# A change to a kernel

A Trainium2 kernel in raw Bass. Each change is traced through the code before it is run; then its result is given, and at the end why.

## The inputs

From the reference program:

~~~python
kernel_name = 'mk_macaron_d1_jaxref_r8_110c62'
~~~

The reference program's inputs, by name, type and shape:

~~~text
L0_attn_hidden_states: float32 [1, 2048, 128]
L0_attn_Wq: float32 [128, 128]
L0_attn_Wk: float32 [128, 128]
L0_attn_Wv: float32 [128, 128]
L0_attn_Wg: float32 [128, 128]
L0_attn_Wo: float32 [128, 128]
L0_attn_sk_w1: float32 [128, 16]
L0_attn_sk_w2: float32 [16, 256]
L0_attn_sk_b2: float32 [256]
L0_attn_sv_w1: float32 [128, 16]
L0_attn_sv_w2: float32 [16, 256]
L0_attn_sv_b2: float32 [256]
L0_attn_gnorm_w: float32 [32]
L0_ffn_shared_gate: float32 [256, 128]
L0_ffn_shared_up: float32 [256, 128]
L0_ffn_shared_down: float32 [128, 256]
L0_ffn_gate_w: float32 [8, 128, 256]
L0_ffn_up_w: float32 [8, 128, 256]
L0_ffn_down_w: float32 [8, 256, 128]
L0_ffn_router_w: float32 [8, 128]
L0_ffn_routing_bias: float32 [8]
~~~

## The kernel

This version passes the check below. Parts that the changes do not touch are left out, as marked.

~~~python
from contextlib import ExitStack
import numpy as np
import concourse.bass as bass
from concourse import mybir
ALU = mybir.AluOpType
ACT = mybir.ActivationFunctionType
F32 = mybir.dt.float32
F16 = mybir.dt.float16
BF16 = mybir.dt.bfloat16
U32 = mybir.dt.uint32
AX_X = mybir.AxisListType.X
P = 128
T = 2048
D = 128
NC = T // P
GT = 4
NG = NC // GT
GW = GT * P
ER = 8
E = ER + 1
I = 256
IH = I // P
EW = 3 * I
H = 4
DK = D // H
M = 64
LOW = 16
HM = H * M
EPS = 1e-5
CLAMP = 32.0
SLOT_ROWS = 6 * LOW + 2
STACK = 3 * DK
STACK_AT = H * STACK + 2 * DK
XS = 64.0
WS = 64.0
HS = 16.0
WF = 3
SPF = NG * E
FIRST = ([(0, g) for g in range(NG)] + [(e, g) for e in range(1, E) for g in (0, 1)]
         + [(e, 2) for e in range(1, E)] + [(e, 3) for e in range(1, E)])
LAST = [max(s for s in range(SPF) if FIRST[s][1] == g) for g in range(NG)]
PREP = [IH * LAST[0] + 6, IH * LAST[0] + 16, IH * LAST[2] + 6]
RING = 4
BY_POOL = 2
C_ID = 0
C_TRI = C_ID + P
C_REST = C_TRI + P
C_LOW = C_REST + P
C_PART = C_LOW + 1
C_HEAD = C_PART + 1
C_IOTA = C_HEAD + H
C_COS = C_IOTA + ER
C_SIN = C_COS + NC * DK // 2
C_END = C_SIN + NC * DK // 2
def by_vector(f, g):
    return 2 if f == 2 or (f, g) in ((0, 0), (1, NG - 1)) else 0
# ... lines 57 to 73 left out
def macaron_kernel(nc, x_in, consts, w_ffn, w_router, router_bias, w_qkvg, w_low, w_slots, w_out, gnorm, out):
    x_d = x_in.rearrange("(g c p) d -> g p c d", p=P, c=GT)
    out_d = out.rearrange("(g c p) d -> g p c d", p=P, c=GT)
    with ExitStack() as ctx:
        def sb(name, shape, dt=F32):
            return ctx.enter_context(nc.sbuf_tensor(name, shape, dt))
        def sem(name):
            return ctx.enter_context(nc.semaphore(name))
# ... lines 82 to 166 left out
        bank = [ctx.enter_context(nc.psum_tensor(f"bank{b}", [P, 512], F32)) for b in range(8)]
# ... lines 168 to 171 left out
        v_ps, g_ps = [bank[6]] * 3 + [bank[1]], [bank[7]] * 4
        state_ps, sum_ps, qk_ps, slots_ps, s_ps, c_ps, vturn_ps, oturn_ps = bank
        q_t_ps = slots_ps[:, 0:P]
        ksum_ps = sum_ps[:, 0:HM]
        qk_t_ps = qk_ps[:, :].bitcast(F16)
        logit_ps, o_ps = s_ps[:, 0:HM], c_ps[:, 0:P]
        vslot_t_ps, proj_ps = vturn_ps[:, 0:HM], vturn_ps[:, HM:2 * HM]
        o_t_ps, y_ps, p_t_ps = oturn_ps[:, 0:P], oturn_ps[:, P:2 * P], oturn_ps[:, HM:2 * HM]
        def stacked(q_block, k_block):
            at, step = q_block * DK, STACK_AT + (k_block - q_block) * DK
            return qk_parts[:, at:at + 2 * step].rearrange("p (a r) -> p a r", a=2)[:, :, 0:H * STACK].rearrange(
                "p a (h r) -> p a h r", h=H)[:, :, :, 0:DK]
# ... lines 184 to 202 left out
        names = ("low_turned low_hi_done low_lo_done v_projected v_copied g_projected gate_silu gate_ready "
                 "projected slots_done clip_done slots_exp rope_parts qk_done "
                 "qk_hi_done qk_lo_done qk_turned qk_t_copied q_t_copied "
                 "s_done vslot_turned vslot_copied sums_done s_mask_done raw_copied state_copied logits_done sums_ln sums_guess "
                 "sums_prod sums_inv sums_added back_done "
                 "blocks_set v_summed "
                 "logit_scaled min_done prob_done prob_summed pinv_done p_turned p_scaled "
                 "a_done a_mask_done o_done o1_done sq_done ss_done o_var_done orstd_done o2_done o3_done o_turned o_copied y_done y_added")
        S = {n: sem(n) for n in names.split()}
# ... lines 212 to 239 left out
        def _(act):
            act.dma_start(wf[:, 0, :], w_ffn[0]).then_inc(experts_loaded[0], 16)
            def split_router():
                act.wait_ge(router_loaded, 32)
                act.activation(wr_hi[:, :], wr[:, :], ACT.Copy, scale=WS).then_inc(wr_hi_done, 1)
            def split_shared():
                act.wait_ge(experts_loaded[0], 16)
                act.activation(w_hi[:, 0, :], wf[:, 0, :], ACT.Copy, scale=WS).then_inc(whi0_done, 1)
            def split_expert(e):
                act.wait_ge(experts_loaded[e], 16)
                act.activation(w_hi[:, e, :], wf[:, e % WF, :], ACT.Copy, scale=WS).then_inc(ehi_done, 1)
            def apply(k, g, first=0, end=None):
                act.wait_ge(shift_done, NG * k + g + 1)
                if NG * k + g >= 2:
                    act.wait_ge(xt_turned, NG * k + g - 1)
                last = GT - by_vector(k, g) if k or g == 0 else GT - BY_POOL
                for c in range(first, last if end is None else end):
                    i = act.activation(xn[:, g % 2, c, :], x[:, g * GT + c, :], ACT.Identity,
                                       bias=shift[:, g, c:c + 1], scale=rstd[:, g, c:c + 1])
                if end is None or end == last:
                    i.then_inc(xn_done, 1)
            def high(k, g):
# ... lines 262 to 282 left out
            def half(s, slot, ih):
                gate_half(s, ih)
                high_half(s, slot, ih)
            def scores(f):
                act.wait_ge(z_done, f + 1)
                act.activation(score[:, :, :], score_z[:, :, :], ACT.Sigmoid).then_inc(score_done, 1)
                act.preload_act_table(ACT.Silu)
# ... lines 290 to 295 left out
            def value_copy(g):
                act.wait_ge(S["v_projected"], g + 1)
                act.activation(v_all[:, g * GT:(g + 1) * GT, :], v_ps[g][:, :].rearrange("p (c d) -> p c d", d=D), ACT.Copy,
                               scale=1.0 / (XS * WS)).then_inc(S["v_copied"], 1)
            def gate_silu(g):
                act.wait_ge(S["g_projected"], g + 1)
                act.activation(gate_raw[:, g * GT:(g + 1) * GT, :], g_ps[g][:, :].rearrange("p (c d) -> p c d", d=D), ACT.Silu,
                               scale=1.0 / (XS * WS)).then_inc(S["gate_silu"], 1)
            def first_ffn():
# ... lines 305 to 321 left out
                for u in range(2 * IH, IH * SPF):
                    gate_half(u // IH, u % IH)
                    high_half((u - 1) // IH, (u - 1) // IH % NG, (u - 1) % IH)
                    if u % 4 == 0 and 4 <= u <= 4 * (E - 1):
                        split_expert(u // 4)
                    if u == 5:
                        scores(0)
                    for g in range(NG - 1):
                        if u == PREP[g] + 3:
                            apply(1, g, 0, 2)
                        elif u == PREP[g] + 4:
                            apply(1, g, 2, GT)
                        elif u == PREP[g] + 6:
                            high(1, g)
                        elif u == PREP[g] + 9:
                            low_copy(g)
                        elif u == PREP[g] + 10:
                            value_copy(g)
                        elif u == PREP[g] + 12:
                            gate_silu(g)
                high_half(SPF - 1, NG - 1, 1)
            def second_ffn():
                with act.Fori(1, E) as e:
                    for g in range(NG):
                        s = SPF + NG * e + g
                        gate_half(s, 0)
                        high_half(s - 1, (g - 1) % NG, 1)
                        gate_half(s, 1)
                        high_half(s, g, 0)
                high_half(IH * SPF - 1, NG - 1, 1)
            def slots_exponent(c, p, n):
                act.wait_ge(S["clip_done"], c + 1)
                if n >= 2:
                    act.wait_ge(S["back_done"], c - 1)
                    act.wait_ge(S["sums_added"], c - 1)
                act.activation(slots[:, p, :], clipped[:, p, :], ACT.Exp, scale=1.0 / WS).then_inc(S["slots_exp"], 1)
            def qk_high(c, p, n):
                act.wait_ge(S["qk_done"], c + 1)
                if n >= 1:
                    act.wait_ge(S["qk_turned"], c)
                act.activation(stacked(0, 0), qk[:, p, :].rearrange("p (a h d) -> p a h d", a=2, h=H), ACT.Copy)
                act.activation(stacked(1, 2), qk[:, p, :].rearrange("p (a h d) -> p a h d", a=2, h=H), ACT.Copy).then_inc(S["qk_hi_done"], 1)
            def copy_qk_parts(c, p, n):
                act.wait_ge(S["qk_turned"], c + 1)
                if n >= 2:
                    act.wait_ge(S["s_done"], c - 1)
                act.activation(qk_t[0:STACK, p, :, :], qk_t_ps[0:STACK, :].rearrange("p (a t) -> p a t", a=2 * H), ACT.Copy).then_inc(S["qk_t_copied"], 1)
            def copy_q(c, p, n):
                act.wait_ge(S["qk_turned"], c + 1)
                act.activation(q_t[:, p, :], q_t_ps, ACT.Copy).then_inc(S["q_t_copied"], 1)
            def sums_log(c, p, n):
                act.wait_ge(S["sums_done"], c + 1)
                if n >= 1:
                    act.wait_ge(S["sums_inv"], c)
                act.activation(slot_ln[:, 0:HM], ksum_ps, ACT.Ln)
                act.wait_ge(S["v_summed"], c + 1)
                act.activation(slot_ln[:, HM:2 * HM], v_sums[:, p, :, :].rearrange("p a t -> p (a t)"), ACT.Ln).then_inc(S["sums_ln"], 1)
            def sums_first_inverse(c, p, n):
                act.wait_ge(S["sums_ln"], c + 1)
                act.activation(slot_i0[:, :], slot_ln[:, :], ACT.Exp, scale=-1.0).then_inc(S["sums_guess"], 1)
            def copy_value_slots(c, p, n):
                act.wait_ge(S["vslot_turned"], c + 1)
                act.wait_ge(S["v_summed"], c + 1)
                if n >= 2:
                    act.wait_ge(S["a_done"], c - 1)
                for j in range(2):
                    rows = slice(j * M, (j + 1) * M)
                    i = act.activation(vslot_t[rows, p, :, j, :], vslot_t_ps[rows, :].rearrange("p (a b) -> p a b", a=2), ACT.Copy)
                i.then_inc(S["vslot_copied"], 1)
            def copy_state(c, p, n):
                if n >= 1:
                    act.wait_ge(S["back_done"], c)
                    if n >= 2:
                        act.wait_ge(S["state_copied"], c - 1)
                    act.activation(state_raw[:, :], state_ps[:, 0:HM + 4 * DK], ACT.Copy).then_inc(S["raw_copied"], 1)
            def soft_exp(c, p, n):
                act.wait_ge(S["min_done"], c + 1)
                if n >= 1:
                    act.wait_ge(S["p_turned"], c)
                    act.wait_ge(S["prob_summed"], c)
                for h in range(H):
                    hs = slice(h * M, (h + 1) * M)
                    i = act.activation(prob[:, hs], logit[:, hs], ACT.Exp, scale=-1.0, bias=logit_min[:, h:h + 1])
                i.then_inc(S["prob_done"], 1)
            def o_square(c, p, n):
                act.wait_ge(S["o1_done"], c + 1)
                if n >= 1:
                    act.wait_ge(S["ss_done"], c)
                act.activation(o_sq[:, :], o1[:, :], ACT.Square).then_inc(S["sq_done"], 1)
            def copy_o(c, p, n):
                act.wait_ge(S["o_turned"], c + 1)
                if n >= 1:
                    act.wait_ge(S["y_done"], c)
                act.activation(o_t[:, :], o_t_ps, ACT.Copy).then_inc(S["o_copied"], 1)
            def attn_step(i, n):
                front, mid, last, end = stages(i, n)
                if mid:
                    sums_log(*mid)
                if mid:
                    sums_first_inverse(*mid)
                if front:
                    qk_high(*front)
                if front:
                    copy_state(*front)
                if front:
                    slots_exponent(*front)
                if n == 1:
                    act.preload_act_table(ACT.Silu)
                    gate_silu(3)
                    act.preload_act_table_set("natural_log_exp_and_others")
                if end:
                    copy_o(*end)
                if front:
                    copy_qk_parts(*front)
                if front:
                    copy_value_slots(*front)
                if mid:
                    soft_exp(*mid)
                if last:
                    o_square(*last)
                if front:
                    copy_q(*front)
            act.preload_act_table(ACT.Silu)
            first_ffn()
            gate_silu(2)
            act.preload_act_table_set("natural_log_exp_and_others")
            zero = stages(0, 0)[0]
            qk_high(*zero)
            slots_exponent(*zero)
            apply(1, 3)
            copy_qk_parts(*zero)
            copy_value_slots(*zero)
            high(1, 3)
            copy_q(*zero)
            low_copy(3)
            value_copy(3)
            attention(act, attn_step)
            act.preload_act_table(ACT.Silu)
            fifteen, out14, out15 = stages(NC + 1, NC + 1)[2], stages(NC + 1, NC + 1)[3], stages(NC + 2, NC + 2)[3]
            apply(2, 0)
            copy_o(*out14)
            high(2, 0)
            o_square(*fifteen)
            apply(2, 1)
            copy_o(*out15)
            half(SPF + 0, 0, 0)
            high(2, 1)
            half(SPF + 0, 0, 1)
            apply(2, 2)
            half(SPF + 1, 1, 0)
            high(2, 2)
            apply(2, 3)
            half(SPF + 1, 1, 1)
            high(2, 3)
            half(SPF + 2, 2, 0)
            half(SPF + 2, 2, 1)
            act.preload_act_table(ACT.Sigmoid)
            scores(1)
            half(SPF + 3, 3, 0)
            gate_half(SPF + 3, 1)
            second_ffn()
        @block.gpsimd
        def _(pool):
            def root(dst, src, n):
                if n:
                    pool.wait_ge(rstd_done, n)
                nc.gpsimd.tensor_scalar(var_e[:, 0:dst.shape[1]], src, EPS, None, ALU.add).then_inc(var_done, 1)
                pool.wait_ge(var_done, n + 1)
                nc.gpsimd.tensor_tensor(dst, var_e[:, 0:dst.shape[1]], power[:, 0:dst.shape[1]], ALU.pow).then_inc(rstd_done, 1)
            def tokens(f, first, end):
                for g in range(first, end):
                    pool.wait_ge(mv_done, NG * f + g + 1)
                    if f and g == 0:
                        pool.wait_ge(xn_done, NG * f)
                    root(rstd[:, g, :], mv[:, g, :, 1], NG * f + g)
                    pool.wait_ge(rstd_done, NG * f + g + 1)
                    nc.gpsimd.tensor_tensor(shift[:, g, :], mv[:, g, :, 0], rstd[:, g, :], ALU.mult).then_inc(product_done, 1)
                    pool.wait_ge(product_done, NG * f + g + 1)
                    nc.gpsimd.tensor_tensor(shift[:, g, :], zeros[:, :], shift[:, g, :], ALU.subtract).then_inc(shift_done, 1)
            def apply(g):
                pool.wait_ge(shift_done, g + 1)
                if g >= 2:
                    pool.wait_ge(xt_turned, g - 1)
                for c in range(GT - BY_POOL, GT):
                    i = nc.gpsimd.tensor_scalar(xn[:, g % 2, c, :], x[:, g * GT + c, :], rstd[:, g, c:c + 1], shift[:, g, c:c + 1],
                                                ALU.mult, ALU.add)
                i.then_inc(xn_pool_done, 1)
            def rest_of(s, slot, ih):
                pool.wait_ge(hhi_done, IH * s + ih + 1)
                nc.gpsimd.tensor_tensor(h_lo[:, slot, ih, :], h32[:, (IH * slot + ih) % RING, :], h_hi[:, slot, ih, :],
                                        ALU.subtract).then_inc(hlo_done, 1)
# ... lines 513 to 518 left out
            def route_weights(f):
                pool.wait_ge(route_step, 8 * f + 7)
                if f:
                    pool.wait_ge(added, 2 * SPF)
                nc.gpsimd.tensor_tensor(wts[:, :, 1:E], pick[:, 0, :, :], pick[:, 1, :, :], ALU.add).then_inc(route_step, 1)
            def root_o(c, p, n):
                pool.wait_ge(S["o_var_done"], c + 1)
                if n >= 1:
                    pool.wait_ge(S["o3_done"], c)
                nc.gpsimd.tensor_tensor(o_rstd[:, :], o_var[:, :], power[:, 0:H], ALU.pow).then_inc(S["orstd_done"], 1)
            def scale_low(scaled):
                pool.wait_ge(attn_loaded, 16 * 9)
                nc.gpsimd.tensor_scalar(scaled, wlow[:, :].unsqueeze(1).broadcast_to([P, 3, 2 * LOW]), WS, None,
                                        ALU.mult).then_inc(wscaled, 1)
            def scale_qkvg(scaled):
                pool.wait_ge(wlo_done, 1)
                nc.gpsimd.tensor_scalar(scaled, wqkvg[:, :], WS, None, ALU.mult).then_inc(wscaled, 1)
            def split_high(hi, scaled, n):
                pool.wait_ge(wscaled, n + 1)
                nc.gpsimd.tensor_copy(hi, scaled).then_inc(whi_done, 1)
            def split_low(lo, scaled, hi, n):
                pool.wait_ge(whi_done, n + 1)
                nc.gpsimd.tensor_tensor(lo, scaled, hi, ALU.subtract).then_inc(wlo_done, 1)
            rows = slice(0, SLOT_ROWS)
            def scale_slots():
                pool.wait_ge(wlo_done, 2)
                nc.gpsimd.tensor_scalar(wsc[rows, :], wslots[rows, :], WS, None, ALU.mult).then_inc(wscaled, 1)
            def slots_part():
                pool.wait_ge(whi_done, 3)
                pool.wait_ge(consts_loaded, 16)
                nc.gpsimd.tensor_scalar(wslots[rows, :], wslots_hi[rows, :], cst[rows, C_PART:C_PART + 1], None, ALU.mult)
            def slots_low():
                nc.gpsimd.tensor_scalar(wsc[rows, :], wsc[rows, :], cst[rows, C_LOW:C_LOW + 1], None,
                                        ALU.mult).then_inc(wscaled, 1)
            def slots_stack():
                pool.wait_ge(wscaled, 4)
                nc.gpsimd.tensor_tensor(wslots_st[rows, :], wsc[rows, :], wslots[rows, :], ALU.add).then_inc(wlo_done, 1)
# ... lines 556 to 572 left out
            def ident_half():
                pool.wait_ge(ident_loaded, 16)
                nc.gpsimd.tensor_copy(ident16[:, :], ident).then_inc(ones_set, 1)
            def gates_of(g):
                pool.wait_ge(S["gate_silu"], g + 1)
                for c in range(g * GT, (g + 1) * GT):
                    i = nc.gpsimd.tensor_tensor(gates[:, c, :], gate_raw[:, c, :], gn[:, :], ALU.mult)
                i.then_inc(S["gate_ready"], 1)
# ... lines 581 to 652 left out
            def qk_low(c, p, n):
                pool.wait_ge(S["qk_hi_done"], c + 1)
                pool.wait_ge(S["qk_done"], c + 1)
                nc.gpsimd.tensor_tensor(stacked(2, 1), qk[:, p, :].rearrange("p (a h d) -> p a h d", a=2, h=H),
                                        stacked(0, 0), ALU.subtract).then_inc(S["qk_lo_done"], 1)
            def gate_o(c, p, n):
                pool.wait_ge(S["o1_done"], c + 1)
                if n >= 1:
                    pool.wait_ge(S["o3_done"], c)
                nc.gpsimd.tensor_tensor(o2[:, :], o1[:, :], gates[:, c, :], ALU.mult).then_inc(S["o2_done"], 1)
            def attn_step(i, n):
                front, mid, last, end = stages(i, n)
                if front:
                    rope_add(*front)
# ... lines 667 to 672 left out
                if n == 1:
                    gates_of(3)
                    pool.wait_ge(S["gate_ready"], NG)
                if last:
                    gate_o(*last)
            def before():
                tokens(2, 0, 1)
# ... lines 680 to 683 left out
            tokens(1, 3, NG)
            zero = stages(0, 0)[0]
            rope_add(*zero)
            qk_low(*zero)
            gates_of(2)
            attention(pool, attn_step, before)
# ... lines 690 to 697 left out
        def _(dve):
            def split_router():
                dve.wait_ge(wr_hi_done, 1)
                nc.vector.scalar_tensor_tensor(wr_lo[:, :], wr[:, :], WS, wr_hi[:, :], ALU.mult, ALU.subtract).then_inc(wr_split, 1)
            def split_shared():
                dve.wait_ge(whi0_done, 1)
                nc.vector.scalar_tensor_tensor(w_lo[:, 0, :], wf[:, 0, :], WS, w_hi[:, 0, :], ALU.mult, ALU.subtract).then_inc(wlo0_done, 1)
            def split_expert(e):
                dve.wait_ge(ehi_done, e)
                nc.vector.scalar_tensor_tensor(w_lo[:, e, :], wf[:, e % WF, :], WS, w_hi[:, e, :], ALU.mult, ALU.subtract).then_inc(elo_done, 1)
# ... lines 708 to 724 left out
            def moments(f, g):
                spread(f, g, 0, GT)
                gather(f, g)
            def apply(f, g):
                dve.wait_ge(rstd_done, NG * f + g + 1)
                if NG * f + g >= 2:
                    dve.wait_ge(xt_turned, NG * f + g - 1)
                for c in range(GT - by_vector(f, g), GT):
                    i = nc.vector.tensor_scalar(xn[:, g % 2, c, :], x[:, g * GT + c, :], mv[:, g, c, 0:1], rstd[:, g, c:c + 1],
                                                ALU.subtract, ALU.mult)
                i.then_inc(xn_last_done, 1)
            def low_part(f, g):
                dve.wait_ge(xt_hi_done, NG * f + g + 1)
                nc.vector.scalar_tensor_tensor(xt_lo[:, g * GW:(g + 1) * GW], xt_ps[f][g][:, :], XS,
                                               xt_hi[:, g * GW:(g + 1) * GW], ALU.mult,
                                               ALU.subtract).then_inc(xt_lo_done, 1)
# ... lines 741 to 746 left out
            def routed(f, n):
                dve.wait_ge(route_step, 8 * f + n)
            def route_best(f):
                dve.wait_ge(score_done, f + 1)
                for c in range(NC):
                    i = nc.vector.max(top[:, c, :], score[:, c, :])
                i.then_inc(route_step, 1)
# ... lines 754 to 759 left out
            def route_sum(f):
                routed(f, 2)
                nc.vector.tensor_copy(top_af[:, :, :], top_at[:, :, 0:2])
                nc.vector.tensor_tensor(top_sum[:, :], top[:, :, 0], top[:, :, 1], ALU.add).then_inc(route_step, 1)
            def route_inverse(f):
                routed(f, 3)
                nc.vector.reciprocal(top_inv[:, :], top_sum[:, :]).then_inc(route_step, 1)
            def route_share(f):
                routed(f, 4)
                nc.vector.scalar_tensor_tensor(share[:, :, :], top[:, :, 0:2], 0.5 / (WS * HS),
                                               top_inv[:, :].unsqueeze(2).broadcast_to([P, NC, 2]), ALU.mult,
                                               ALU.mult).then_inc(route_step, 1)
# ... lines 772 to 795 left out
            def low_rest(g):
                dve.wait_ge(S["low_hi_done"], g + 1)
                rows = slice(4 * LOW, 6 * LOW)
                nc.vector.scalar_tensor_tensor(low_st[rows, g * GW:(g + 1) * GW], low_ps[g][rows, :], 1.0 / (XS * WS),
                                               low_st[rows, g * GW:(g + 1) * GW], ALU.mult,
                                               ALU.subtract).then_inc(S["low_lo_done"], 1)
# ... lines 802 to 840 left out
                    for g in range(NG - 1):
                        if u == PREP[g]:
                            spread(1, g, 0, 2)
                        elif u == PREP[g] + 1:
                            spread(1, g, 2, GT)
                            gather(1, g)
                        elif u == PREP[g] + 7:
                            low_part(1, g)
                        elif u == PREP[g] + 10:
                            low_rest(g)
                for s in (SPF - 2, SPF - 1):
                    for j in range(2):
                        add_half(s, *FIRST[s], j)
            def second_step(s, e, g, e2):
                for ih in range(IH):
                    hidden(s, g, ih)
                    add_half(s - 2, e if g >= 2 else e2, (g - 2) % NG, ih)
            def second_ffn():
                second_step(SPF + NG, 1, 0, 0)
                route_sum(1)
                route_inverse(1)
                second_step(SPF + NG + 1, 1, 1, 0)
                route_share(1)
                route_pick(1)
                routed(1, 8)
                for g in range(2, NG):
                    second_step(SPF + NG + g, 1, g, 0)
                with dve.Fori(2, E) as e:
                    for g in range(NG):
                        second_step(SPF + NG * e + g, e, g, e - 1)
                for g in (NG - 2, NG - 1):
                    for j in range(2):
                        add_half(SPF + NG * (E - 1) + g, E - 1, g, j)
            def rope_multiply(c, p, n):
                if n >= 1:
                    dve.wait_ge(S["qk_done"], c)
                dve.wait_ge(S["projected"], c + 1)
                half = DK // 2
                src = proj_ps.rearrange("p (a b j) -> p a b j", b=2, j=half)
                dst = rope_s[:, :].rearrange("p (a b j) -> p a b j", b=2, j=half)
                cos = cst[:, bass.ds(C_COS + c * half, half)]
                sin = cst[:, bass.ds(C_SIN + c * half, half)]
                nc.vector.tensor_tensor(rope_c[:, :].rearrange("p (a j) -> p a j", j=half),
                                        proj_ps.rearrange("p (a j) -> p a j", j=half),
                                        cos.unsqueeze(1).broadcast_to([P, 4 * H, half]), ALU.mult)
                nc.vector.tensor_tensor(dst[:, :, 0, :], src[:, :, 1, :],
                                        sin.unsqueeze(1).broadcast_to([P, 2 * H, half]), ALU.mult)
                nc.vector.tensor_tensor(dst[:, :, 1, :], src[:, :, 0, :],
                                        sin.unsqueeze(1).broadcast_to([P, 2 * H, half]), ALU.mult).then_inc(S["rope_parts"], 1)
            def clip_slots(c, p, n):
                dve.wait_ge(S["slots_done"], c + 1)
                if n >= 2:
                    dve.wait_ge(S["slots_exp"], c - 1)
                nc.vector.tensor_scalar(clipped[:, p, :], slots_ps[:, :], CLAMP * WS, -CLAMP * WS, ALU.min,
                                        ALU.max).then_inc(S["clip_done"], 1)
            def mask_s(c, p, n):
                dve.wait_ge(S["s_done"], c + 1)
                if n >= 2:
                    dve.wait_ge(S["logits_done"], c - 1)
                nc.vector.tensor_tensor(s_masked[:, p, :, :], s_ps[:, :].rearrange("p (h t) -> p h t", h=H),
                                        tri.unsqueeze(1).broadcast_to([P, H, P]), ALU.mult).then_inc(S["s_mask_done"], 1)
            def value_sums(c, p, n):
                dve.wait_ge(S["vslot_turned"], c + 1)
                if n >= 2:
                    dve.wait_ge(S["sums_prod"], c - 1)
                if n >= 1:
                    dve.wait_ge(S["v_summed"], c)
                for a in range(2):
                    i = nc.vector.tensor_tensor_scan(v_sums[:, p, a, :], ones32[:, :], vslot_t_ps[:, a * P:(a + 1) * P],
                                                     v_sums[:, 1 - p, a, P - 1:P], ALU.mult, ALU.add)
                i.then_inc(S["v_summed"], 1)
            def sums_product(c, p, n):
                dve.wait_ge(S["sums_guess"], c + 1)
                if n >= 1:
                    dve.wait_ge(S["sums_inv"], c)
                nc.vector.tensor_tensor(slot_zi[:, 0:HM], ksum_ps, slot_i0[:, 0:HM], ALU.mult)
                nc.vector.tensor_tensor(slot_zi[:, HM:2 * HM], v_sums[:, p, :, :].rearrange("p a t -> p (a t)"), slot_i0[:, HM:2 * HM],
                                        ALU.mult).then_inc(S["sums_prod"], 1)
            def sums_inverse(c, p, n):
                dve.wait_ge(S["sums_prod"], c + 1)
                nc.vector.scalar_tensor_tensor(slot_inv[:, p, :], slot_zi[:, :], 2.0, slot_i0[:, :], ALU.subtract,
                                               ALU.mult).then_inc(S["sums_inv"], 1)
            def soft_scale(c, p, n):
                dve.wait_ge(S["logits_done"], c + 1)
                dve.wait_ge(S["sums_inv"], c + 1)
                if n >= 1:
                    dve.wait_ge(S["prob_done"], c)
                nc.vector.scalar_tensor_tensor(logit[:, :], logit_ps, DK ** -0.5, slot_inv[:, p, 0:HM], ALU.mult,
                                               ALU.mult).then_inc(S["logit_scaled"], 1)
            def soft_min(c, p, n):
                dve.wait_ge(S["logit_scaled"], c + 1)
                lv = logit[:, :].rearrange("p (h m) -> p h m", h=H)
                nc.vector.tensor_reduce(logit_min[:, :], lv, AX_X, ALU.min).then_inc(S["min_done"], 1)
            def prob_scale(c, p, n):
                dve.wait_ge(S["p_turned"], c + 1)
                dve.wait_ge(S["sums_inv"], c + 1)
                if n >= 2:
                    dve.wait_ge(S["o_done"], c - 1)
                nc.vector.scalar_tensor_tensor(p_t[:, p, :, :].rearrange("p a t -> p (a t)"), p_t_ps, -1.0, slot_inv[:, p, HM:2 * HM],
                                               ALU.mult, ALU.mult).then_inc(S["p_scaled"], 1)
            def prob_total(c, p, n):
                dve.wait_ge(S["prob_done"], c + 1)
                nc.vector.reduce_sum(prob_sum[:, :], prob[:, :].rearrange("p (h m) -> p h m", h=H), AX_X).then_inc(S["prob_summed"], 1)
            def prob_invert(c, p, n):
                dve.wait_ge(S["prob_summed"], c + 1)
                if n >= 2:
                    dve.wait_ge(S["o1_done"], c - 1)
                nc.vector.reciprocal(prob_inv[:, p, :], prob_sum[:, :]).then_inc(S["pinv_done"], 1)
            def mask_a(c, p, n):
                dve.wait_ge(S["a_done"], c + 1)
                if n >= 1:
                    dve.wait_ge(S["o_done"], c)
                nc.vector.tensor_tensor(a_masked[:, :, :], c_ps[:, :].rearrange("p (h t) -> p h t", h=H),
                                        tri.unsqueeze(1).broadcast_to([P, H, P]), ALU.mult).then_inc(S["a_mask_done"], 1)
            def norm_shares(c, p, n):
                dve.wait_ge(S["o_done"], c + 1)
                dve.wait_ge(S["pinv_done"], c + 1)
                if n >= 1:
                    dve.wait_ge(S["o2_done"], c)
                    dve.wait_ge(S["sq_done"], c)
                nc.vector.tensor_tensor(o1[:, :].rearrange("p (h d) -> p h d", h=H), o_ps.rearrange("p (h d) -> p h d", h=H),
                                        prob_inv[:, p, :].unsqueeze(2).broadcast_to([P, H, DK]), ALU.mult).then_inc(S["o1_done"], 1)
            def norm_squares(c, p, n):
                dve.wait_ge(S["sq_done"], c + 1)
                nc.vector.reduce_sum(o_ss[:, :], o_sq[:, :].rearrange("p (h d) -> p h d", h=H), AX_X).then_inc(S["ss_done"], 1)
            def norm_variance(c, p, n):
                dve.wait_ge(S["ss_done"], c + 1)
                if n >= 1:
                    dve.wait_ge(S["orstd_done"], c)
                nc.vector.tensor_scalar(o_var[:, :], o_ss[:, :], DK * EPS, None, ALU.add).then_inc(S["o_var_done"], 1)
            def norm_apply(c, p, n):
                dve.wait_ge(S["orstd_done"], c + 1)
                dve.wait_ge(S["o2_done"], c + 1)
                if n >= 1:
                    dve.wait_ge(S["o_turned"], c)
                nc.vector.scalar_tensor_tensor(o3[:, :].rearrange("p (h d) -> p h d", h=H), o2[:, :].rearrange("p (h d) -> p h d", h=H),
                                               DK ** 0.5, o_rstd[:, :].unsqueeze(2).broadcast_to([P, H, DK]), ALU.mult,
                                               ALU.mult).then_inc(S["o3_done"], 1)
            def add_y(c, p, n):
                dve.wait_ge(S["y_done"], c + 1)
                nc.vector.tensor_tensor(x[:, c, :], y_ps, x[:, c, :], ALU.add).then_inc(S["y_added"], 1)
            def attn_step(i, n):
                front, mid, last, end = stages(i, n)
                if front:
                    rope_multiply(*front)
                if end:
                    norm_squares(*end)
                if last:
                    prob_total(*last)
                if last:
                    prob_scale(*last)
                if end:
                    norm_variance(*end)
                if front:
                    clip_slots(*front)
                if last:
                    prob_invert(*last)
                if mid:
                    sums_product(*mid)
                if end:
                    norm_apply(*end)
                if mid:
                    sums_inverse(*mid)
                if last:
                    mask_a(*last)
                if mid:
                    soft_scale(*mid)
                if front:
                    value_sums(*front)
                if end:
                    add_y(*end)
                if mid:
                    soft_min(*mid)
                if last:
                    norm_shares(*last)
                if front:
                    mask_s(*front)
            def before():
                moments(2, 0)
            nc.vector.memset(zero16[:, :], 0.0).then_inc(zeros_set, 1)
            nc.vector.memset(wts[:, :, 0:1], 0.5 / (WS * HS)).then_inc(shared_set, 1)
            first_ffn()
            zero = stages(0, 0)[0]
            moments(1, 3)
            clip_slots(*zero)
            rope_multiply(*zero)
            apply(1, 3)
            value_sums(*zero)
            low_part(1, 3)
            mask_s(*zero)
            low_rest(3)
            attention(dve, attn_step, before)
            fifteen, out14, out15 = stages(NC + 1, NC + 1)[2], stages(NC + 1, NC + 1)[3], stages(NC + 2, NC + 2)[3]
            norm_squares(*out14)
            prob_total(*fifteen)
            prob_scale(*fifteen)
            norm_variance(*out14)
            prob_invert(*fifteen)
            apply(2, 0)
            norm_apply(*out14)
            mask_a(*fifteen)
            moments(2, 1)
            add_y(*out14)
            low_part(2, 0)
            norm_shares(*fifteen)
            norm_squares(*out15)
            norm_variance(*out15)
            moments(2, 2)
            apply(2, 1)
            norm_apply(*out15)
            add_y(*out15)
            moments(2, 3)
            hidden(SPF, 0, 0)
            low_part(2, 1)
            apply(2, 2)
            hidden(SPF, 0, 1)
            hidden(SPF + 1, 1, 0)
            apply(2, 3)
            low_part(2, 2)
            hidden(SPF + 1, 1, 1)
            low_part(2, 3)
            add_half(SPF, 0, 0, 0)
            hidden(SPF + 2, 2, 0)
            add_half(SPF, 0, 0, 1)
            hidden(SPF + 2, 2, 1)
            route_z(1)
            add_half(SPF + 1, 0, 1, 0)
            hidden(SPF + 3, 3, 0)
            route_best(1)
            add_half(SPF + 1, 0, 1, 1)
            hidden(SPF + 3, 3, 1)
            route_which(1)
            second_ffn()
        @block.tensor
        def _(pe):
            mm = nc.tensor.matmul
            def turn(k, g):
                n = NG * k + g
                pe.wait_ge(xn_done, n + 1)
                if k == 0 and g:
                    pe.wait_ge(xn_pool_done, g)
                elif by_vector(k, g):
                    pe.wait_ge(xn_last_done, g + 3 if k == 2 else k + 1)
                if k == 2 and g == 0:
                    pe.wait_ge(S["v_summed"], NC)
                    pe.wait_ge(S["vslot_copied"], NC)
                elif k == 2 and g == 3:
                    pe.wait_ge(S["y_added"], NC)
                elif k:
                    pe.wait_ge(xt_lo_done, n)
                    if g == 0:
                        pe.wait_ge(z_done, 1)
                    elif g < 3:
                        pe.wait_ge(S["v_copied"], g)
                    else:
                        pe.wait_ge(added, 2 * SPF)
                elif g >= 2:
                    pe.wait_ge(xt_lo_done, n - 1)
                for c in range(GT):
                    i = nc.tensor.transpose(xt_ps[k][g][:, c * P:(c + 1) * P], xn[:, g % 2, c, :], ident)
                i.then_inc(xt_turned, 1)
# ... lines 1102 to 1113 left out
            def wcols(parts, e, at, n):
                return parts[:, e, at:at + n]
# ... lines 1116 to 1174 left out
            def second_ffn():
# ... lines 1176 to 1181 left out
                for g in (NG - 2, NG - 1):
                    for j in range(2):
                        down_half(SPF + NG * (E - 1) + g, g, E - 1, j)
            def keep_busy(ps, count):
                for _ in range(count):
                    mm(ps[:, 0:HM + 4 * DK], zero16[:, 0:P], zero16[:, :], start=True, stop=True)
            def three(dst, a, b, signal):
                mm(dst, a[0], b[0], start=True, stop=False)
                mm(dst, a[0], b[1], start=False, stop=False)
                mm(dst, a[1], b[0], start=False, stop=True).then_inc(signal, 1)
            def low_project(g):
                ts = slice(g * GW, (g + 1) * GW)
                pe.wait_ge(xt_lo_done, NG + g + 1)
                if g == 0:
                    pe.wait_ge(wlo_done, 2)
                else:
                    pe.wait_ge(S["gate_silu"], g)
                three(low_ps[g], (wlow_hi[:, :, :], wlow_lo[:, :, :]), (xt_hi[:, ts], xt_lo[:, ts]), S["low_turned"])
# ... lines 1200 to 1207 left out
            def value_project(g):
                if g == 3:
                    pe.wait_ge(hmul_done, IH * SPF)
                token_project(g, v_ps[g], 2 * D, S["v_projected"])
            def gate_project(g):
                pe.wait_ge(S["low_lo_done"], g + 1)
                token_project(g, g_ps[g], 3 * D, S["g_projected"])
            def project(c, p, n):
                if n >= 1:
                    pe.wait_ge(S["v_summed"], c)
                    pe.wait_ge(S["vslot_copied"], c)
                else:
                    pe.wait_ge(S["v_copied"], NG - 1)
                three(proj_ps, (xt_hi[:, bass.ds(c * P, P)], xt_lo[:, bass.ds(c * P, P)]),
                      (wqkvg_hi[:, 0:2 * D], wqkvg_lo[:, 0:2 * D]), S["projected"])
            def slot_logits(c, p, n):
# ... lines 1224 to 1230 left out
                mm(slots_ps[:, :], low_st[0:SLOT_ROWS, bass.ds(c * P, P)], wslots_st[0:SLOT_ROWS, :], start=True,
                   stop=True).then_inc(S["slots_done"], 1)
            def turn_qk(c, p, n):
                pe.wait_ge(S["qk_lo_done"], c + 1)
                pe.wait_ge(S["clip_done"], c + 1)
                if n >= 1:
                    pe.wait_ge(S["qk_t_copied"], c)
                nc.tensor.transpose(q_t_ps, qk[:, p, 0:D], ident)
                for a in range(2):
                    for h in range(H):
                        at = a * STACK_AT + h * STACK
                        i = nc.tensor.transpose(qk_t_ps[0:STACK, (a * H + h) * P:(a * H + h + 1) * P], qk_parts[:, at:at + STACK], ident16[:, :])
                i.then_inc(S["qk_turned"], 1)
            def scores(c, p, n):
                pe.wait_ge(S["qk_t_copied"], c + 1)
                if n >= 1:
                    pe.wait_ge(S["logit_scaled"], c)
                else:
                    pe.wait_ge(added, 2 * SPF)
                for h in range(H):
                    i = mm(s_ps[:, h * P:(h + 1) * P], qk_t[0:STACK, p, H + h, :], qk_t[0:STACK, p, h, :], start=True, stop=True)
                i.then_inc(S["s_done"], 1)
            def turn_v(c, p, n):
                pe.wait_ge(S["slots_exp"], c + 1)
                pe.wait_ge(S["rope_parts"], c + 1)
                for a in range(2):
                    i = nc.tensor.transpose(vslot_t_ps[:, a * P:(a + 1) * P], slots[:, p, HM + a * P:HM + (a + 1) * P], ident)
                i.then_inc(S["vslot_turned"], 1)
            def running_sums(c, p, n):
                pe.wait_ge(S["slots_exp"], c + 1)
                if n == 0:
                    pe.wait_ge(S["v_copied"], NG)
                mm(ksum_ps, tri, slots[:, p, 0:HM], start=(n == 0), stop=True, skip_group_check=True).then_inc(S["sums_done"], 1)
# ... lines 1264 to 1269 left out
            def logits_of_chunk(c, p, n):
                pe.wait_ge(S["s_mask_done"], c + 1)
                for h in range(H):
                    hs = slice(h * M, (h + 1) * M)
                    i = mm(logit_ps[:, hs], s_masked[:, p, h, :], slots[:, p, hs], start=(n == 0), stop=True, skip_group_check=True)
                i.then_inc(S["logits_done"], 1)
            def add_sums(c, p, n):
                pe.wait_ge(S["sums_prod"], c + 1)
                mm(ksum_ps, rest, slots[:, p, 0:HM], start=False, stop=True, skip_group_check=True).then_inc(S["sums_added"], 1)
            def add_state(c, p, n):
                if n >= 1:
                    pe.wait_ge(S["raw_copied"], c)
                mm(state_ps[:, 0:HM], qk[:, p, D:2 * D], slots[:, p, 0:HM], start=False, stop=True, skip_group_check=True)
                for a in range(2):
                    i = mm(state_ps[:, HM + a * 2 * DK:HM + (a + 1) * 2 * DK], slots[:, p, HM + a * P:HM + (a + 1) * P],
                           v_all[:, c, a * 2 * DK:(a + 1) * 2 * DK], start=False, stop=True, skip_group_check=True)
                i.then_inc(S["back_done"], 1)
            def turn_p(c, p, n):
                pe.wait_ge(S["prob_done"], c + 1)
                if n >= 1:
                    pe.wait_ge(S["p_scaled"], c)
                else:
                    pe.wait_ge(S["gate_silu"], NG)
                if n >= 2:
                    pe.wait_ge(S["y_added"], c - 1)
                for a in range(2):
                    i = nc.tensor.transpose(p_t_ps[:, a * P:(a + 1) * P], prob[:, a * P:(a + 1) * P], ident)
                i.then_inc(S["p_turned"], 1)
            def weights_a(c, p, n):
                pe.wait_ge(S["p_scaled"], c + 1)
                pe.wait_ge(S["vslot_copied"], c + 1)
                if n >= 1:
                    pe.wait_ge(S["o1_done"], c)
                for a in range(2):
                    for j in range(2):
                        i = mm(c_ps[:, (2 * a + j) * P:(2 * a + j + 1) * P], vslot_t[:, p, a, j, :], p_t[:, p, a, :], start=True, stop=True)
                i.then_inc(S["a_done"], 1)
            def outputs(c, p, n):
                pe.wait_ge(S["a_mask_done"], c + 1)
                for h in range(H):
                    hs = slice(h * DK, (h + 1) * DK)
                    if n >= 1 and h % 2 == 0:
                        pair = slice(h * DK, (h + 2) * DK)
                        mm(o_ps[:, pair], p_t[:, p, h // 2, :], state[:, p, HM + h * DK:HM + (h + 2) * DK],
                           start=True, stop=True, skip_group_check=True)
                    i = mm(o_ps[:, hs], a_masked[:, h, :], v_all[:, c, hs], start=(n == 0), stop=True, skip_group_check=True)
                i.then_inc(S["o_done"], 1)
            def turn_o(c, p, n):
                pe.wait_ge(S["o3_done"], c + 1)
                if n >= 1:
                    pe.wait_ge(S["y_added"], c)
                if n + 1 < NC:
                    pe.wait_ge(S["p_scaled"], c + 2)
                nc.tensor.transpose(o_t_ps, o3[:, :], ident).then_inc(S["o_turned"], 1)
            def out_proj(c, p, n):
                pe.wait_ge(S["o_copied"], c + 1)
                mm(y_ps, o_t[:, :], wo[:, :], start=True, stop=True).then_inc(S["y_done"], 1)
            def attn_step(i, n):
                front, mid, last, end = stages(i, n)
                if front:
                    project(*front)
                if mid:
                    running_sums(*mid)
                if last:
                    turn_p(*last)
                if mid:
                    add_state(*mid)
                if front:
                    slot_logits(*front)
                keep_busy(c_ps, BUSY.get((n, "slot_logits"), 0))
                if mid:
                    logits_of_earlier(*mid)
                if mid:
                    logits_of_chunk(*mid)
                keep_busy(c_ps, BUSY.get((n, "logits_of_chunk"), 0))
                if last:
                    weights_a(*last)
                if mid:
                    add_sums(*mid)
                keep_busy(c_ps, BUSY.get((n, "add_sums"), 0))
                if end:
                    turn_o(*end)
                if front:
                    turn_v(*front)
                keep_busy(c_ps, BUSY.get((n, "turn_v"), 0))
                if front:
                    turn_qk(*front)
                keep_busy(c_ps, BUSY.get((n, "turn_qk"), 0))
                if end:
                    out_proj(*end)
                if last:
                    outputs(*last)
                if front:
                    scores(*front)
                keep_busy(c_ps, BUSY.get((n, "scores"), 0))
            pe.wait_ge(zeros_set, 1)
            keep_busy(bank[0], 20)
            pe.wait_ge(ident_loaded, 16)
            first_ffn()
            pe.wait_ge(hmul_done, IH * SPF)
            mm(state_ps[:, 0:HM + 4 * DK], zero16[:, 0:P], zero16[:, :], start=True, stop=True, skip_group_check=True)
            pe.wait_ge(consts_loaded, 16)
            pe.wait_ge(ones_set, 3)
            zero = stages(0, 0)[0]
            project(*zero)
            slot_logits(*zero)
            keep_busy(qk_ps, 6)
            turn_v(*zero)
            turn_qk(*zero)
            keep_busy(sum_ps, 4)
            turn(1, 3)
            scores(*zero)
            low_project(3)
            value_project(3)
            gate_project(3)
            attention(pe, attn_step)
            fifteen, out14, out15 = stages(NC + 1, NC + 1)[2], stages(NC + 1, NC + 1)[3], stages(NC + 2, NC + 2)[3]
            turn_p(*fifteen)
            weights_a(*fifteen)
            turn(2, 0)
            turn_o(*out14)
            out_proj(*out14)
            outputs(*fifteen)
            unit(SPF, 0, 0, 0, NG * 2 + 1)
            unit(SPF, 0, 0, 1)
            turn_o(*out15)
            turn(2, 1)
            out_proj(*out15)
            unit(SPF + 1, 0, 1, 0, NG * 2 + 2)
            turn(2, 2)
            unit(SPF + 1, 0, 1, 1)
            down_half(SPF, 0, 0, 0)
            turn(2, 3)
            unit(SPF + 2, 0, 2, 0, NG * 2 + 3)
            down_half(SPF, 0, 0, 1)
            unit(SPF + 2, 0, 2, 1)
            down_half(SPF + 1, 1, 0, 0)
            for g in range(NG):
                router(1, g)
            unit(SPF + 3, 0, 3, 0, NG * 2 + 4)
            down_half(SPF + 1, 1, 0, 1)
            unit(SPF + 3, 0, 3, 1)
            second_ffn()
BUSY = {(1, "add_sums"): 5, (1, "logits_of_chunk"): 5, (1, "slot_logits"): 6, (1, "turn_qk"): 5}
def stages(i, n):
    return [(i - late, (n - late) % 2, n - late) if 0 <= n - late < NC else None
            for late in range(4)]
def attention(eng, step, before=None):
    for i in range(1, 4):
        step(i, i)
    with eng.Fori(2, NC // 2) as k:
        step(2 * k, 4)
        step(2 * k + 1, 5)
    if before:
        before()
    step(NC, NC)
def kernel(**inputs):
    import numpy as _np
    import concourse.bacc as _bacc
    from concourse import mybir as _mybir
    from concourse.bass_utils import run_bass_kernel_spmd as _run
    a = {k.replace("L0_", ""): _np.asarray(v) for k, v in inputs.items()}
    gate = _np.concatenate([a["ffn_shared_gate"].T[None], a["ffn_gate_w"]])
    up = _np.concatenate([a["ffn_shared_up"].T[None], a["ffn_up_w"]])
    down = _np.concatenate([a["ffn_shared_down"].T[None], a["ffn_down_w"]])
    down = down.reshape(E, IH, P, D).transpose(0, 2, 1, 3).reshape(E, P, IH * D)
    slots = _np.zeros((P, 2 * HM), _np.float32)
    slots[0:LOW, 0:HM] = a["attn_sk_w2"]
    slots[LOW:2 * LOW, HM:] = a["attn_sv_w2"]
    slots[2 * LOW, 0:HM] = a["attn_sk_b2"]
    slots[2 * LOW, HM:] = a["attn_sv_b2"]
    arrays = {
        "x": a["attn_hidden_states"].reshape(T, D),
        "consts": constants(),
# ... lines 1444 to 1450 left out
        "gnorm": _np.broadcast_to(_np.tile(a["attn_gnorm_w"], H), (P, D)),
# ... lines 1452 to 1454 left out
    args = [nc.dram_tensor(k, v.shape, _mybir.dt.from_np(v.dtype), kind="ExternalInput").ap() for k, v in arrays.items()]
    args.append(nc.dram_tensor("out_dram", (T, D), _mybir.dt.float32, kind="ExternalOutput").ap())
# ... lines 1457 to 1460 left out
~~~

## The check

Each version is built for the chip and then run in the instruction-level simulator with its race detector on. The run must end, and the outputs must be finite and agree with the reference within bounds. A version can fail by a data race, a semaphore race, a deadlock, NaN or inf, wrong values, a read of memory that it has not written, or a refusal by the build. The simulator fills memory that was never written with NaN and refuses most reads of bytes that still belong to an earlier tile.

## Change 1, to the kernel above

~~~diff
--- before.py
+++ after.py
@@ -381,7 +381,6 @@
                 act.activation(slot_i0[:, :], slot_ln[:, :], ACT.Exp, scale=-1.0).then_inc(S["sums_guess"], 1)
             def copy_value_slots(c, p, n):
                 act.wait_ge(S["vslot_turned"], c + 1)
-                act.wait_ge(S["v_summed"], c + 1)
                 if n >= 2:
                     act.wait_ge(S["a_done"], c - 1)
                 for j in range(2):
@@ -429,12 +428,12 @@
                     act.preload_act_table(ACT.Silu)
                     gate_silu(3)
                     act.preload_act_table_set("natural_log_exp_and_others")
+                if front:
+                    copy_value_slots(*front)
+                if front:
+                    copy_qk_parts(*front)
                 if end:
                     copy_o(*end)
-                if front:
-                    copy_qk_parts(*front)
-                if front:
-                    copy_value_slots(*front)
                 if mid:
                     soft_exp(*mid)
                 if last:
@@ -983,12 +982,14 @@
                 front, mid, last, end = stages(i, n)
                 if front:
                     rope_multiply(*front)
-                if end:
-                    norm_squares(*end)
+                if mid:
+                    mask_s(*mid)
                 if last:
                     prob_total(*last)
                 if last:
                     prob_scale(*last)
+                if end:
+                    norm_squares(*end)
                 if end:
                     norm_variance(*end)
                 if front:
@@ -1013,8 +1014,6 @@
                     soft_min(*mid)
                 if last:
                     norm_shares(*last)
-                if front:
-                    mask_s(*front)
             def before():
                 moments(2, 0)
             nc.vector.memset(zero16[:, :], 0.0).then_inc(zeros_set, 1)
@@ -1027,7 +1026,6 @@
             apply(1, 3)
             value_sums(*zero)
             low_part(1, 3)
-            mask_s(*zero)
             low_rest(3)
             attention(dve, attn_step, before)
             fifteen, out14, out15 = stages(NC + 1, NC + 1)[2], stages(NC + 1, NC + 1)[3], stages(NC + 2, NC + 2)[3]
@@ -1329,6 +1327,8 @@
                 if front:
                     project(*front)
                 if mid:
+                    scores(*mid)
+                if mid:
                     running_sums(*mid)
                 if last:
                     turn_p(*last)
@@ -1344,23 +1344,20 @@
                 keep_busy(c_ps, BUSY.get((n, "logits_of_chunk"), 0))
                 if last:
                     weights_a(*last)
+                if front:
+                    turn_v(*front)
+                if front:
+                    turn_qk(*front)
+                keep_busy(c_ps, BUSY.get((n, "turn_qk"), 0))
                 if mid:
                     add_sums(*mid)
                 keep_busy(c_ps, BUSY.get((n, "add_sums"), 0))
                 if end:
                     turn_o(*end)
-                if front:
-                    turn_v(*front)
-                keep_busy(c_ps, BUSY.get((n, "turn_v"), 0))
-                if front:
-                    turn_qk(*front)
-                keep_busy(c_ps, BUSY.get((n, "turn_qk"), 0))
+                if last:
+                    outputs(*last)
                 if end:
                     out_proj(*end)
-                if last:
-                    outputs(*last)
-                if front:
-                    scores(*front)
                 keep_busy(c_ps, BUSY.get((n, "scores"), 0))
             pe.wait_ge(zeros_set, 1)
             keep_busy(bank[0], 20)
@@ -1378,7 +1375,6 @@
             turn_qk(*zero)
             keep_busy(sum_ps, 4)
             turn(1, 3)
-            scores(*zero)
             low_project(3)
             value_project(3)
             gate_project(3)
~~~

### Trace

1. Hunks in order.
- ACT `copy_value_slots`: loses `act.wait_ge(S["v_summed"], c + 1)`; reads `vslot_t_ps` (bank 6).
- ACT step: order becomes `copy_value_slots`, `copy_qk_parts`, `copy_o`.
- DVE step: `mask_s` moves from front (end of step) to mid (after `rope_multiply`); `norm_squares` follows `prob_scale`; `mask_s(*zero)` is dropped.
- PE step: `scores` goes from front to mid, after `project`; `turn_v` and `turn_qk` precede `add_sums`; `outputs` precedes `out_proj`; the `turn_v` busy call and `scores(*zero)` are dropped.

2. Does each chunk still get one `scores` and one `mask_s`? Step i has mid chunk i-1, so i=1 covers chunk 0, step 2 chunk 1, and `step(NC, NC)` chunk 15. Inside the loop `step(2 * k, 4)` gives mid (2k-1, 1, 3), the right parity. `s_done` and `s_mask_done` each reach 16.

3. Bank 4: can `scores(1)` in step 2 overwrite live data? It waits `logit_scaled` >= 1, met by `soft_scale(0)` in DVE step 1. `logits_of_chunk(1)` waits `s_mask_done` >= 2, given by `mask_s(1)` early in DVE step 2. `logits_of_earlier` is partly left out; its position after `scores` on PE is kept. Chunk 0 still waits `added` >= 2*SPF. Bank 4 is handled.

4. `qk_t[p]`: `copy_qk_parts(2)` waits `s_done` >= 1, from `scores(0)` in step 1. The later `scores(1)` reads the other slot, and chunk 3 waits `s_done` >= 2. No overwrite.

5. Can the new order stall? Take a middle step i=8. PE: `project(8)`, `scores(7)`, `running_sums(7)`, `turn_p(6)`, `add_state(7)`, slot logits, logits(7), `weights_a(6)`, `turn_v(8)`, `turn_qk(8)`. DVE supplies rope(8), mask(7), `prob_scale(6)` and clip(8) ahead of its wait for `turn_v(8)`. ACT's `copy_value_slots(8)` needs `a_done` >= 7, and `weights_a(6)` is issued before `turn_v(8)`. ACT's `copy_o(5)` needs `turn_o(5)`, which now follows `turn_qk(8)`; that needs `clip_done`, `qk_lo_done` and the previous `qk_t_copied`, all available. `turn_o(5)` also needs `o3_done` from `norm_apply(5)`, whose inputs come from step 7. `add_y(5)` waits `out_proj(5)`, which needs `copy_o(5)`, ahead of `soft_exp(7)` on ACT. No cycle among the printed lines; `mask_state` and the middle of Pool's step are left out.

6. Other moved PE work. `add_sums(7)` waits `sums_prod` >= 8, and `slots_exponent(8)` only needs `sums_added` >= 7, so the delay is harmless. `outputs(6)` waits `a_mask_done` >= 7 before overwriting bank 5. `out_proj` writes bank 7 after `o_copied`, and `turn_o` already waited `p_scaled` >= 7. Nonzero `keep_busy(c_ps, ...)` calls occur only at n=1, where `last` is None, so no output chunk lives in bank 5. At step NC mid is chunk 15, last 14, end 13; the tail calls continue from there.

7. What did the removed `v_summed` wait order? DVE `value_sums` waits `vslot_turned` >= c+1 and scans `vslot_t_ps[:, a * P:(a + 1) * P]`. ACT `copy_value_slots` waits the same count and reads `vslot_t_ps[rows, :]`. Both are on bank 6, all four quadrants. The data alone needed no order between two readers, but the Trainium skill, page "PSUM — Partial Sum Buffer", states that ScalarE-read with VectorE-read on one bank and quadrant raises a collision, even for the same bytes.

8. Could another wait order them? At chunk 0, ACT passes `copy_qk_parts`, with `qk_turned` >= 1; PE issues that turn right after `turn_v`, without waiting for `value_sums`. ACT's earlier `apply(1, 3)` waits `shift_done` and `xt_turned`, neither produced by `value_sums`. At i=8, ACT's `sums_log(7)` waits `v_summed` >= 8, chunk 7 only; the scan for chunk 8 raises it to 9. `a_done` >= 7 concerns chunk 6. In the other direction, `value_sums` waits `sums_prod` >= 7 and `v_summed` >= 8, never `vslot_copied` >= 9. PE's `project` waits for both counts, but only before the next write. Nothing closes this pair in either direction.

9. Does timing separate them? ACT now copies right after `slots_exponent`, and DVE scans after `soft_scale`; both become eligible on the same transpose. Overlap is possible, not certain every trip, but the accesses stay unordered from chunk 0 through chunk 15.

10. Weighing: the moved scores and masks hold, and no stall was found. The only open fault is the ACT/DVE read pair on bank 6. The forecast is a PSUM bank conflict reported as a data race; the residual doubt is whether the detector counts two reads that may miss each other in time.

Verdict before the run: it fails with a data race (chance of passing: 23 in 100).

### Result

The version failed with a data race.

~~~text
PsumBankConflict: PSUM bank conflict (core 0): Activation READ(bank6) and the earlier DVE READ(bank6) both use PSUM bank 6, partitions 0-31, and nothing orders them: the earlier instruction is DVE instruction #351 and engine Activation is only synchronized with DVE instructions through #347.
Prior Instruction I-2320 : DVE TensorScalarPtr out=[dt.float32@v_sums_set+128:[[512, 128], [1, 128]]] in=[dt.float32@ones32_set:[[128, 128], [1, 128]], dt.float32@v_sums_set+511:[[512, 128], [1, 1]], dt.float32@bank6_set+128:[[512, 128], [1, 128]]] op0=AluOpType.mult reverse0=False op1=AluOpType.add reverse1=False apply_transpose=False is_tensor_scalar_addr=False is_scalar_tensor_tensor=True is_tensor_tensor_scan=True negate_second_output=False  update:S[v_summed]++1
Current Instruction I-628 : ACT Activation wait:S[vslot_turned]>=1 out=[dt.float32@vslot_t_set:[[1024, 64], [256, 2], [1, 128]]] in=[dt.float32@bank6_set:[[512, 64], [1, 256]], 0, 1, 0] func=ActivationFunctionType.Copy 
~~~

## Trying a fix

Steps 7 and 8 found this. I-628 is `copy_value_slots(0)`, past `vslot_turned` >= 1; I-2320, DVE #351, is a scan of `value_sums(0)`, while Activation knows DVE only through #347. Restoring the deleted `v_summed` wait orders every chunk without reversing the new order.

~~~diff
--- before.py
+++ after.py
@@ -382,4 +382,5 @@
             def copy_value_slots(c, p, n):
                 act.wait_ge(S["vslot_turned"], c + 1)
+                act.wait_ge(S["v_summed"], c + 1)
                 if n >= 2:
                     act.wait_ge(S["a_done"], c - 1)
~~~

Both scans of a chunk finish before ACT reads bank 6. The risk is a stall, since ACT now waits for DVE before `copy_qk_parts`, `copy_o` and `soft_exp`. Before `value_sums(8)`, DVE needs only the earlier `soft_exp(6)`, `o_square(5)` and `slots_exponent(8)`; `add_y(5)` comes after it. PE reaches `turn_v(8)` without a later ACT result. No printed wait closes a cycle; left-out lines and another hidden fault remain the doubt. Chance of passing: 88 in 100.

The patched version passed the check.

The run confirms that the restored wait clears the conflict and that no stall follows; the patched version was not run on a chip. It cures the fault, but takes back the deletion of the wait: ACT's steps again hold the copy behind the scans. DVE's `value_sums` is the other place for a wait, on `vslot_copied`. "needs only the earlier" is false: `sums_product(7)` also waits for `sums_guess`, from ACT's `sums_first_inverse(7)`.

## Why change 1 failed

The rule is the checker's: two engines that use one PSUM bank and the same partitions must be ordered, even when both only read. Before the change, ACT's own wait put the copy after the scans. A chip would be harmed too whenever the two reads overlap: the Trainium skill, page "PSUM — Partial Sum Buffer", says that such a collision mostly returns wrong data. This kernel's chip behaviour is not run.

The trace in hindsight. The forecast was right. Steps 7 and 8 decided it, and they hold.

Step 5 is false in "whose inputs come from step 7". At i=8 `o2` for chunk 5 comes from step 7, but `o_rstd` follows `norm_variance(5)`, which DVE issues in step 8. No cycle follows from that.

Step 9's "right after `slots_exponent`" fails at i=1, where `gate_silu(3)` and the table preloads stand between. Its order also fails for chunk 0, handled before the steps: on ACT `apply(1, 3)` and `copy_qk_parts` stand between, and DVE scans after `apply(1, 3)`, before any `soft_scale`.

The result settles the closing doubt: the detector does count two reads, already at chunk 0. Step 5 left `mask_state` and part of Pool's step open. The patched version keeps the moved scores and masks and passes, so they were not faults under this check.

To carry over. When a wait between ScalarE and VectorE is removed because both only read PSUM, check whether they share a bank and quadrant. If so, one must still be ordered after the other's completion, in either direction, by a direct wait or by a chain of waits.
